# A change to a kernel

A Trainium2 kernel in raw Bass. Each change is traced through the code before it is run; then its result is given, and at the end why.

## The inputs

From the reference program:

~~~python
kernel_name = 'mk_metaformer_d2_conv_nhwc768_r4_4c4161'
~~~

The reference program's inputs, by name, type and shape:

~~~text
x: float32 [8, 16, 16, 192]
L0_conv_qkv_w: float32 [576, 192]
L0_conv_qkv_b: float32 [576]
L0_conv_proj_w: float32 [192, 192]
L0_conv_proj_b: float32 [192]
L0_conv_rel_pos_h: float32 [27, 16]
L0_conv_rel_pos_w: float32 [27, 16]
L0_ffn_in_weight: float32 [768, 192]
L0_ffn_in_bias: float32 [768]
L0_ffn_out_weight: float32 [768, 192]
L1_conv_w1: complex64 [4, 48, 48]
L1_conv_b1: complex64 [4, 48]
L1_conv_w2: complex64 [4, 48, 48]
L1_conv_b2: complex64 [4, 48]
L1_conv_Wb: float32 [192, 192]
L1_conv_bb: float32 [192]
L1_ffn_gate_w: float32 [8, 192]
L1_ffn_w1: float32 [8, 192, 768]
L1_ffn_b1: float32 [8, 768]
L1_ffn_w2: float32 [8, 768, 192]
L1_ffn_b2: float32 [8, 192]
~~~

## The kernel

This version passes the check below. Parts that the changes do not touch are left out, as marked.

~~~python
from contextlib import ExitStack
import concourse.bass as bass
from concourse import mybir
F32 = mybir.dt.float32
BF16 = mybir.dt.bfloat16
I32 = mybir.dt.int32
ALU = mybir.AluOpType
ACT = mybir.ActivationFunctionType
X = mybir.AxisListType.X
ds = bass.ds
P = 128
NIMG = 8
SIDE = 16
TOK = SIDE * SIDE
NTOK = NIMG * TOK
NT = NTOK // P
D = 192
C = 96
WS = 14
WIN = WS * WS
NH = 12
HD = 16
NPAIR = NH // 2
MAINC = WS * SIDE
EDGE = TOK - WIN
PAD0 = P
PAD1 = WIN - PAD0
KBLK = TOK + PAD1
KCOLS = PAD0 + NIMG * KBLK
HALF = 64
KROWS = HALF + 48
# ... lines 32 to 35 left out
HT = HID // P
FREQ = SIDE * (SIDE // 2 + 1)
FT = FREQ // 2
NE = 8
NTILE = 39
CAP = NTOK + P
FREE = NE * CAP
# ... lines 43 to 48 stand in the diff
MAX_AHEAD = 10
MAX_AT = [range(a, b) for a, b in ((10, 12), (12, 14), (14, 16), (16, 18), (18, 20), (20, 20),
                                   (0, 2), (2, 5), (5, 8), (8, 10))]
MAX_BANKS = (0, 1, 7)
SCORE_BANKS = (2, 3, 4)
LINKS = 31
# ... lines 55 to 60 stand in the diff
        def sb(name, shape, dt=F32, stack=ctx):
            return stack.enter_context(nc.sbuf_tensor(name, shape, dt))
        def sem(name):
            return ctx.enter_context(nc.semaphore(name))
        def dram(name, shape, dt=F32):
            return nc.dram_tensor(name, shape, dt, kind="Internal").ap()
        ps = ctx.enter_context(nc.psum_tensor("ps", [P, 8, 512], F32))
        q_d = [dram(f"q_d{k}", (D, NTOK), dt) for k, dt in enumerate((F32, BF16))]
        k_d = [dram(f"k_d{k}", (D, KCOLS), dt) for k, dt in enumerate((F32, BF16))]
        rel_d = [[dram(f"rel{r}_d{k}", (NH * WS, NTOK), dt) for r in "hw"] for k, dt in enumerate((F32, BF16))]
# ... lines 71 to 73 left out
        ident = sb("ident", [P, P])
        stat = sb("stat", [P, NT, 6])
        mv = sb("mv", [P, NT, 2])
        rstd = sb("rstd", [P, NT])
# ... lines 78 to 83 stand in the diff
        ka = sb("ka", [KROWS, 2, KCOLS], stack=att)
        kb = sb("kb", [KROWS, 2, KCOLS], BF16, stack=att)
        negm = sb("negm", [P, 2, 32], stack=att)
        nege = sb("nege", [P, 2, 8], stack=att)
# ... lines 88 to 109 stand in the diff
        ot = sb("ot", [P, 2, 512], stack=att)
        ott = sb("ott", [P, 512], stack=att)
        onr = sb("onr", [P, 512], stack=att)
# ... lines 113 to 186 left out
        carry4 = down("carry4", [1, 1])
# ... lines 188 to 197 stand in the diff
                 "a_x a_xf a_p1 a_y1 a_p2 a_y2 a_out moe_in xz "
                 "n_stat n_aggr n_var n_sd n_inv g_n g_t g_xt g_ps gchain g_exp g_both g_col g_rank g_run g_slot g_tab sc0 sc1 "
# ... lines 200 to 220 stand in the diff
                    copy(out_[:, :, 4 * WS * j:4 * WS * (j + 1)].rearrange("p b (r w) -> p r b w", r=4),
                         rows[:, :, 0:n].rearrange("p r (b w) -> p r b w", b=NIMG), "relh_ok")
                    copy(out_[:, :, MAINC + 8 * j:MAINC + 8 * (j + 1)].rearrange("p b (r w) -> p r b w", r=4),
                         rows[:, :, n:P].rearrange("p r (b w) -> p r b w", b=NIMG), "relh_ok")
                else:
                    cols = bank.rearrange("p (r b h) -> p r b h", r=4, b=NIMG)
                    full = out_[:, :, 0:MAINC].rearrange("p b (h w) -> p w b h", w=WS)
                    if j < 3:
                        copy(full[:, 4 * j:4 * j + 4], cols, "relw_ok")
# ... lines 230 to 237 stand in the diff
            return slice(e * HALF, e * HALF + AUG)
# ... lines 239 to 243 left out
        def _(sp):
            for name in from_one:
                sp.sem_inc(s[name], 1)
            def tokens(j):
                sp.dma_start(x[:, 4 * j:4 * j + 4, :], a["xp"].rearrange("t p d -> p t d")[:, 4 * j:4 * j + 4, :]
# ... lines 249 to 291 stand in the diff
                    r = e * HALF
                    sq = s[("lb" if low else "lf") + str(n)]
                    if queries_keys:
                        sp.dma_start(Q[r:r + HD, n, :], q_d[low][ds(HD * e + 2 * HD * p, HD), :]).then_inc(sq, 16)
                        sp.dma_start(K[r:r + HD, n, :], k_d[low][ds(HD * e + 2 * HD * p, HD), :]).then_inc(sq, 16)
                    if positions:
                        for kind in range(2):
                            sp.dma_start(Q[r + HD + WS * kind:r + HD + WS * (kind + 1), n, :],
                                         rel_d[low][kind][ds(WS * e + 2 * WS * p, WS), :]).then_inc(sq, 16)
            def max_rows(p, n):
                sp.wait_ge(s["m_row_ok"], 2 * p + 2)
                for e in range(2):
                    r = e * HALF + AUG - 1
                    row = qa[r:r + 1, n, :].rearrange("o (b t) -> o b t", b=NIMG)[:, :, 0:WIN]
                    sp.dma_start(row, mrow[8 * e:8 * e + 8, n, :]).then_inc(s["m_in"], 16)
                    row = qa[r:r + 1, n, :].rearrange("o (bp par t) -> o bp par t", bp=NIMG // 2, par=2)
# ... lines 308 to 338 stand in the diff
                    for e in range(2):
                        r = HALF * par + 32 * e
                        src = ot[r:r + HD, :, :].rearrange("p k t -> p (k t)").rearrange("p (bp t) -> p bp t", bp=4)
                        if to_dram:
                            dst = o_d[HD * e + 2 * HD * p:HD * e + 2 * HD * p + HD, :]
                        else:
                            first = HD * e + 2 * HD * p - C
# ... lines 346 to 424 left out
        def _(pool):
            done = [0]
            def alone(ins):
# ... lines 428 to 453 stand in the diff
            def late_op(ins):
                ins.then_inc(s["ones_ok"], 1)
# ... lines 456 to 462 stand in the diff
            late_op(nc.gpsimd.memset(xnp[:, :, :, BLK:], 1.0))
            nc.gpsimd.dma_start(wproj[0:C], a["wproj"][0:C]).then_inc(s["w2_in"], 16)
            nc.gpsimd.dma_start(wproj[C:C + 1], a["wproj"][C:C + 1]).then_inc(s["w2_in"], 16)
            for dst, name in ((wb, "wb"), (win, "win"), (wout, "wout"), (dft, "dft"), (idft, "idft"), (ab1, "ab1")):
                nc.gpsimd.dma_start(dst[:], a[name]).then_inc(s["w2_in"], 16)
            nc.gpsimd.dma_start(aw1[:], a["aw1"]).then_inc(s["w2_in"], 16)
            nc.gpsimd.dma_start(aw2[:], a["aw2"]).then_inc(s["w2_in"], 16)
            pool.wait_ge(s["w2_in"], 16 * 10)
# ... lines 471 to 518 left out
        def _(act):
            def copy(dst, src, done):
                nc.scalar.activation(dst, src, ACT.Copy).then_inc(s[done], 1)
# ... lines 522 to 525 left out
            act.wait_ge(s["spare_ok"], 1)
            prepare(ACT.Sqrt)
            parts = [0]
            def deviation(lo, hi):
# ... lines 530 to 559 stand in the diff
                        turn_max(p + 1, 1 - n)
                    act.wait_ge(s["t_ps"], 20 * p + tu + 1)
                    if tu < 4:
                        dst, src = pte[:, tu % 2, tu // 2, :], ps[:, SCORE_BANKS[tu % 3], 0:NIMG * EDGE]
                    else:
                        dst, src = pt[:, (tu - 4) % 8, :], ps[0:98, SCORE_BANKS[tu % 3], 0:2 * WIN]
                    nc.scalar.activation(dst, src, ACT.Exp).then_inc(s["t_exp"], 1)
            def turn_max(p, n):
                act.wait_ge(s["m_turned"], p + 1)
                nc.scalar.activation(mrow[:, n, :], ps[0:16, MAX_BANKS[2], 0:WIN], ACT.Copy).then_inc(s["m_row_ok"], 1)
# ... lines 570 to 577 stand in the diff
            exps(NPAIR - 2, 0, True)
            exps(NPAIR - 1, 1, False)
            def turned_tokens(group):
                act.wait_ge(s["t4"], 1 + group + 1)
                for c in range(2):
                    copy(xt[:, c, :], ps[:, c, :], "xt4_ok")
            def turned_hidden(group):
                act.wait_ge(s["t4"], 1 + group + 1)
# ... lines 586 to 676 left out
        def _(dve):
# ... lines 678 to 696 left out
            nc.vector.memset(spare[:], 1.0).then_inc(s["spare_ok"], 1)
# ... lines 698 to 704 left out
            def normal_image(u, t):
# ... lines 706 to 757 stand in the diff
                    e, b = mu % 2, mu // 2
                    dst = negm[0:98, n, 8 * e + b:8 * e + b + 17:16]
                    src = ps[0:98, MAX_BANKS[mu % 3], 0:2 * WIN].rearrange("p (q k) -> p q k", q=2)
                else:
                    e, hb = mu % 2, (mu - 16) // 2
                    dst = nege[:, n, 4 * e + 2 * hb:4 * e + 2 * hb + 2]
                    src = ps[:, MAX_BANKS[mu % 3], :].rearrange("p (q k) -> p q k", q=2)
                nc.vector.tensor_reduce(dst, src, X, ALU.max, negate=True).then_inc(s["m_red"], 1)
# ... lines 766 to 785 left out
            def pair(p, n):
# ... lines 787 to 793 left out
                for mu in range(MAX_AHEAD):
                    if p + 2 < NPAIR:
                        maxima(p + 2, n, mu)
# ... lines 797 to 807 stand in the diff
                pair(p, p % 2)
# ... lines 809 to 812 left out
            def onto_residual(t, bank, made, group_tile=None):
                xi = x[:, ds(t, 2), :]
                nc.vector.tensor_tensor(xi, xi, ps[:, bank, 0:2 * D].rearrange("p (k d) -> p k d", k=2), ALU.add
                                        ).then_inc(s["res"], 1)
# ... lines 817 to 1098 left out
        def _(pe):
            mm = nc.tensor.matmul
            def two(dst, lhs, rhs):
# ... lines 1102 to 1167 stand in the diff
                                      start=True, stop=True)
                        elif i < WS:
                            last = mm(dst, table, qi[:, :, i:MAINC:WS], start=True, stop=True)
# ... lines 1171 to 1178 stand in the diff
                    pe.wait_ge(s["m_row_ok"], 2 * p)
                if mu >= 3:
                    pe.wait_ge(s["m_red"], 20 * p + mu - 2)
# ... lines 1182 to 1261 left out
            def pair(p, n):
                first = p == 0
                for j in range(10):
# ... lines 1265 to 1270 left out
                    for mu in mus[:2]:
                        max_unit(whose, buf, mu)
# ... lines 1273 to 1279 stand in the diff
                    for mu in mus[2:]:
                        max_unit(whose, buf, mu)
# ... lines 1282 to 1299 stand in the diff
                pair(p, p % 2)
# ... lines 1301 to 1522 left out
def constants():
# ... lines 1524 to 1527 left out
    kconst = np.zeros((32, KCOLS), np.float32)
    def put(col, kh, kw, pens):
        kconst[kh, col] = 1
# ... lines 1531 to 1533 left out
        kconst[31, col] = 1
# ... lines 1535 to 1546 left out
    qconst = np.zeros((4, NIMG, TOK), np.float32)
    for i in range(3):
        qconst[i][:, win == i + 1] = BIG
    qconst = qconst.reshape(4, NTOK)
# ... lines 1551 to 1561 left out
    free_rows[:, D] = NTOK + np.arange(P)
# ... lines 1563 to 1568 stand in the diff
        "rev": np.broadcast_to(np.arange(NE, 0, -1, dtype=np.float32), (P, 4, NE)),
# ... lines 1570 to 1580 left out
def chunked(w, bias=None):
    import numpy as np
    n = w.shape[1]
    out = np.zeros((C + (bias is not None), 2, n), np.float32)
    out[:C] = w.reshape(2, C, n).transpose(1, 0, 2)
    if bias is not None:
        out[C, 1] = bias
    return out
def packed(w, b):
    import numpy as np
    cols = w.reshape(D, HT, P)
# ... lines 1592 to 1597 stand in the diff
    out = np.zeros((n * r, n * c), blocks.dtype)
    for i in range(n):
        out[i * r:(i + 1) * r, i * c:(i + 1) * c] = blocks[i]
    return out
def layout(v):
    import numpy as np
# ... lines 1604 to 1614 stand in the diff
    for n in range(4):
        first = HALF * (n % 2)
# ... lines 1617 to 1626 left out
        for part in range(2):
# ... lines 1628 to 1653 left out
~~~

## The check

Each version is built for the chip and then run in the instruction-level simulator with its race detector on. The run must end, and the outputs must be finite and agree with the reference within bounds. A version can fail by a data race, a semaphore race, a deadlock, NaN or inf, wrong values, a read of memory that it has not written, or a refusal by the build. The simulator fills memory that was never written with NaN and refuses most reads of bytes that still belong to an earlier tile.

## Change 1, to the kernel above

~~~diff
--- before.py
+++ after.py
@@ -43,6 +43,8 @@
 GROUPS = NT // 4
 DX = D + 4
 XB = 4
+FULL_Q, FULL_K, FULL_B, HALF_QK, HALF_B, WV = 0, P, 2 * P, 2 * P + C + C, 3 * P + C + C, 3 * P + 4 * C
+WQKV = WV + 3 * D
 W1W = HT * P + HT // 2 * P + HT
 BIG = -1.0e30
 DOWN, UP = 122144, 181376
@@ -55,6 +57,10 @@
 EARLY = 9
 INVERT_AT = 2
 TURN_AT = 6
+REL_BANKS = ((0, 1, 7, 4), (5, 6, 2, 3), (4, 2, 3, 5), (6, 4, 2, 3))
+VALUE_BANKS = ((2, 3), (5, 6))
+VALUES_AT = {1: 3, 4: 4, 7: 5}
+LAST_REL_AT = {10: 2, 15: 3}
 PRODUCT_AT = {3: 0, 4: 1, 6: 2, 8: 3}
 def metaformer(nc, a, out):
     with ExitStack() as ctx:
@@ -78,6 +84,7 @@
         spare = sb("spare", [1, 16])
         att = ExitStack()
         v_all = sb("v_all", [P, 2 * NIMG + NIMG + 1, D], stack=att)
+        bv = sb("bv", [P, D], stack=att)
         vp = sb("vp", [P, 2, 2 * NIMG + NIMG + 1, 2, 32], stack=att)
         qa = sb("qa", [KROWS, 2, NTOK], stack=att)
         qb = sb("qb", [KROWS, 2, NTOK], BF16, stack=att)
@@ -88,22 +95,20 @@
         mrow = sb("mrow", [16, 2, WIN], stack=att)
         erow = sb("erow", [8, 2, P], stack=att)
         pre = ExitStack()
-        qt = sb("qt", [C, 2, NTOK], stack=pre)
-        relh = sb("relh", [C, WS, 84], stack=pre)
-        relw = sb("relw", [C, WS, 84], stack=pre)
-        lowq = sb("lowq", [C, 2, NTOK], BF16, stack=pre)
-        rels = sb("rels", [84, 2, NTOK], stack=pre)
-        proj = ExitStack()
-        xn1 = sb("xn1", [P, 2, 2, D], stack=proj)
-        xt1 = sb("xt1", [C + 1, 2, 2, KBLK], stack=proj)
-        pad_x = sb("pad_x", [C + 1, 2, PAD0], stack=proj)
-        wqkv = sb("wqkv", [C + 1, 2, 3 * D], stack=proj)
-        kst = sb("kst", [C, 2, 2, KBLK], stack=proj)
-        kpad = sb("kpad", [C, 2, PAD0], stack=proj)
-        lowk = sb("lowk", [C, 2, 2, KBLK], BF16, stack=proj)
-        lowp = sb("lowp", [C, 2, PAD0], BF16, stack=proj)
-        proj.close()
-        lowr = sb("lowr", [84, 2, NTOK], BF16, stack=pre)
+        qt = sb("qt", [P, 2, NTOK], stack=pre)
+        lowq = sb("lowq", [P, 2, NTOK], BF16, stack=pre)
+        kst = sb("kst", [P, 2, 2, KBLK], stack=pre)
+        kpad = sb("kpad", [P, 2, PAD0], stack=pre)
+        lowk = sb("lowk", [P, 2, 2, KBLK], BF16, stack=pre)
+        lowp = sb("lowp", [P, 2, PAD0], BF16, stack=pre)
+        xn1 = sb("xn1", [P, 2, 2, D], stack=pre)
+        bqk = sb("bqk", [P, 6], stack=pre)
+        rel8 = sb("rel8", [P, 2, WS, 8 * WS], stack=pre)
+        rel4 = sb("rel4", [P, 2, WS, 4 * WS], stack=pre)
+        rels = sb("rels", [8 * WS, 2, NTOK], stack=pre)
+        xt1 = sb("xt1", [P, NIMG, 2, KBLK], stack=pre)
+        wqkv = sb("wqkv", [P, WQKV], stack=pre)
+        lowr = sb("lowr", [8 * WS, 2, NTOK], BF16, stack=pre)
         pre.close()
         pt = sb("pt", [98, 8, 2 * WIN], stack=att)
         pte = sb("pte", [P, 2, 2, NIMG * EDGE], stack=att)
@@ -188,10 +193,10 @@
         xtm = down("xtm", [C, 2, 512])
         xst = down("xst", [P, 2, 2, P])
         rows = [over_xh("rows0", [P, 4, DX])] + [ht_end(f"rows{k}", [P, 4, DX]) for k in (1, 2)] + [rows3]
-        names = ("spare_ok x_in0 x_in1 x_in2 x_in3 ident_in rel_in w1_in w2_in w3_in "
+        names = ("spare_ok x_in0 x_in1 x_in2 x_in3 ident_in b_in rel_in w1_in wv_in w2_in w3_in "
                  "stat_ok aggr_ok var_ok sd_ok rstd_ok ones_ok zero_ok "
-                 "n1 t1 xt1_ok q1_ps k1_ps v1_ps q1_ok k1_ok v1_ok k1_out0 k1_out1 q1_out kp_out "
-                 "rel_ps relh_ok relw_ok rel_out0 rel_out1 low_ok k1_low q1_low c_low0 c_low1 "
+                 "n1 t1 xt1_ok q1_ps k1_ps b1_ps v1_ps q1_ok k1_ok v1_ok k1_out0 k1_out1 q1_out kp_out "
+                 "rel_ps relh_ok relw_ok rel_out0 rel_out1 low_ok0 low_ok1 low_ok2 low_ok3 k1_low q1_low bks_ok pad_ok "
                  "const_in lb0 lb1 lf0 lf1 v_pair "
                  "m_ps m_red m_turned m_row_ok m_in t_ps t_exp pv o_zero o_tr o_rec o_nrm o_ok o_out o_last0 o_last1 "
                  "ao_in p_ps res n4 t4 xt4_ok h_ps h_ok f_ps "
@@ -200,21 +205,24 @@
                  "tchain free_in res_out0 res_out1 "
                  "xs_in0 xs_in1 xs_in2 xs_in3 e_t e_xt e_wc e_h e_g e_y e_yb e_place e_wd e_w e_ys added0 added1")
         s = {n: sem(n) for n in names.split()}
-        from_one = ("xt1_ok q1_ok k1_ok k1_low v1_ok t1 k1_out0 k1_out1 o_ok t_exp pv o_out res t4 f_ps "
+        from_one = ("o_ok t_exp pv o_out res t4 f_ps "
                     "a_x a_y2 a_out e_ys").split()
         block = ctx.enter_context(nc.Block())
         def rel_done(eng, r):
-            eng.wait_ge(s[("relh_ok", "relw_ok")[r % 2]], (8, 5)[r % 2] * (r // 2 + 1))
+            eng.wait_ge(s[("relh_ok", "relw_ok")[r % 2]], (8, 5, 16, 11)[r])
         def keys_stored(eng):
             for k in range(2):
-                eng.wait_ge(s[f"k1_out{k}"], 1 + 16 * 4 * (NIMG // 2))
+                eng.wait_ge(s[f"k1_out{k}"], 64 * (NIMG // 2))
             eng.wait_ge(s["kp_out"], 64)
+        def last_heads(i, keys=False):
+            first = HALF * ((i >= NIMG // 2) != keys)
+            return slice(first, first + HALF)
         def rel_copies(eng, copy, r):
             kind = r % 2
             out_ = rels[:, kind, :].rearrange("p (b t) -> p b t", b=NIMG)
             for j in range(4):
                 eng.wait_ge(s["rel_ps"], 4 * r + j + 1)
-                bank = ps[0:84, 4 * kind + j, :]
+                bank = ps[0:8 * WS, REL_BANKS[r][j], :]
                 if kind == 0:
                     rows = bank.rearrange("p (r x) -> p r x", r=4)
                     n = NIMG * WS
@@ -230,8 +238,29 @@
                     else:
                         copy(full[:, 12:14], cols[:, 0:2], "relw_ok")
                         copy(out_[:, :, MAINC:].rearrange("p b (h w) -> p w b h", w=2), cols[:, 2:4], "relw_ok")
-        def low_rows(n):
-            return (qb[:, n, :], qa[:, n, :]), (kb[:, n, :], ka[:, n, :])
+        def last_rel_copies(eng, copy, r):
+            kind = r % 2
+            eng.wait_ge(s[f"rel_out{kind}"], 32)
+            for j in range(4):
+                jj, g = j // 2, j % 2
+                out_ = rels[0:4 * WS, kind, g * NTOK // 2:(g + 1) * NTOK // 2].rearrange("p (b t) -> p b t", b=4)
+                eng.wait_ge(s["rel_ps"], 4 * r + j + 1)
+                bank = ps[0:4 * WS, REL_BANKS[r][j], :]
+                if kind == 0:
+                    rows = bank.rearrange("p (r x) -> p r x", r=8)
+                    n = 4 * WS
+                    copy(out_[:, :, 8 * WS * jj:8 * WS * (jj + 1)].rearrange("p b (r w) -> p r b w", r=8),
+                         rows[:, :, 0:n].rearrange("p r (b w) -> p r b w", b=4), "relh_ok")
+                    copy(out_[:, :, MAINC + 16 * jj:MAINC + 16 * (jj + 1)].rearrange("p b (r w) -> p r b w", r=8),
+                         rows[:, :, n:HALF].rearrange("p r (b w) -> p r b w", b=4), "relh_ok")
+                else:
+                    cols = bank.rearrange("p (r b h) -> p r b h", r=8, b=4)
+                    full = out_[:, :, 0:MAINC].rearrange("p b (h w) -> p w b h", w=WS)
+                    if jj == 0:
+                        copy(full[:, 0:8], cols, "relw_ok")
+                    else:
+                        copy(full[:, 8:14], cols[:, 0:6], "relw_ok")
+                        copy(out_[:, :, MAINC:].rearrange("p b (h w) -> p w b h", w=2), cols[:, 6:8], "relw_ok")
         def key_cols(b):
             return PAD0 + b * KBLK
         def head(e):
@@ -249,43 +278,33 @@
                              ).then_inc(s[f"x_in{j}"], 16)
             tokens(0)
             sp.dma_start(ident[:], a["ident"]).then_inc(s["ident_in"], 16)
-            sp.dma_start(wqkv[0:C], a["wqkv"][0:C]).then_inc(s["w1_in"], 16)
-            sp.dma_start(wqkv[C:C + 1], a["wqkv"][C:C + 1]).then_inc(s["w1_in"], 16)
+            sp.dma_start(wqkv[:, 0:WV], a["wqkv"][:, 0:WV]).then_inc(s["w1_in"], 16)
+            sp.dma_start(bqk[:, 0:4], a["bqk"]).then_inc(s["b_in"], 16)
             for j in range(1, 4):
                 tokens(j)
-            sp.dma_start(relh[:], a["relh"]).then_inc(s["rel_in"], 16)
-            sp.dma_start(relw[:], a["relw"]).then_inc(s["rel_in"], 16)
-            sp.wait_ge(s["zero_ok"], 8)
-            for n in range(2):
-                for e in range(2):
-                    sp.dma_start(qa[e * HALF + 44:e * HALF + 48, n, :], a["qconst"]).then_inc(s["const_in"], 16)
-                    sp.dma_start(ka[e * HALF + 16:e * HALF + 48, n, :], a["kconst"]).then_inc(s["const_in"], 16)
+            sp.dma_start(wqkv[:, WV:], a["wqkv"][:, WV:]).then_inc(s["wv_in"], 16)
+            sp.dma_start(bv[:], a["bv"].broadcast_to([P, D])).then_inc(s["b_in"], 16)
+            sp.dma_start(rel8[:], a["rel8"]).then_inc(s["rel_in"], 16)
+            sp.dma_start(rel4[:], a["rel4"]).then_inc(s["rel_in"], 16)
+            sp.wait_ge(s["pad_ok"], 8)
+            for low, pad in enumerate((kpad, lowp)):
+                sp.dma_start(k_d[low][0:P, 0:PAD0], pad[:, 0, :]).then_inc(s["kp_out"], 16)
+                sp.dma_start(k_d[low][P:D, 0:PAD0], pad[0:HALF, 1, :]).then_inc(s["kp_out"], 16)
+            for i in range(NIMG):
+                u = i % 2
+                cols = slice(PAD0 + i * KBLK, PAD0 + (i + 1) * KBLK)
+                sp.wait_ge(s["k1_low"], 2 * i + 2)
+                for low, src in enumerate((kst, lowk)):
+                    sp.dma_start(k_d[low][0:P, cols], src[:, u, 0, :]).then_inc(s[f"k1_out{u}"], 16)
+                    sp.dma_start(k_d[low][P:D, cols], src[last_heads(i, True), u, 1, :]).then_inc(s[f"k1_out{u}"], 16)
             sp.dma_start(xs_d[FREE:, :], a["free_rows"]).then_inc(s["free_in"], 16)
-            with sp.Fori(0, NIMG // 2) as it:
-                for u in range(2):
-                    sp.wait_ge(s["k1_low"], 1 + 2 * it + u + 1)
-                    for gq in range(2):
-                        sp.dma_start(k_d[0][gq * C:(gq + 1) * C, ds(PAD0 + KBLK * u + it * (2 * KBLK), KBLK)],
-                                     kst[:, u, gq, :]).then_inc(s[f"k1_out{u}"], 16)
-                        sp.dma_start(k_d[1][gq * C:(gq + 1) * C, ds(PAD0 + KBLK * u + it * (2 * KBLK), KBLK)],
-                                     lowk[:, u, gq, :]).then_inc(s[f"k1_out{u}"], 16)
-            sp.wait_ge(s["q1_ok"], 1 + NIMG)
-            for gq in range(2):
-                sp.dma_start(q_d[0][gq * C:(gq + 1) * C, :], qt[:, gq, :]).then_inc(s["q1_out"], 16)
-            sp.wait_ge(s["q1_low"], 1)
-            for gq in range(2):
-                sp.dma_start(q_d[1][gq * C:(gq + 1) * C, :], lowq[:, gq, :]).then_inc(s["q1_out"], 16)
-            sp.wait_ge(s["k1_ok"], 1 + NIMG + 1)
-            sp.wait_ge(s["k1_low"], 1 + NIMG + 1)
-            for gq in range(2):
-                sp.dma_start(k_d[0][gq * C:(gq + 1) * C, 0:PAD0], kpad[:, gq, :]).then_inc(s["kp_out"], 16)
-                sp.dma_start(k_d[1][gq * C:(gq + 1) * C, 0:PAD0], lowp[:, gq, :]).then_inc(s["kp_out"], 16)
             def store_rels(r):
-                gq, kind = r // 2, r % 2
+                kind, rows = r % 2, (slice(0, 8 * WS), slice(8 * WS, 12 * WS))[r // 2]
+                n = rows.stop - rows.start
                 rel_done(sp, r)
-                sp.dma_start(rel_d[0][kind][gq * 84:(gq + 1) * 84, :], rels[:, kind, :]).then_inc(s[f"rel_out{kind}"], 16)
-                sp.wait_ge(s["low_ok"], r + 1)
-                sp.dma_start(rel_d[1][kind][gq * 84:(gq + 1) * 84, :], lowr[:, kind, :]).then_inc(s[f"rel_out{kind}"], 16)
+                sp.dma_start(rel_d[0][kind][rows, :], rels[0:n, kind, :]).then_inc(s[f"rel_out{kind}"], 16)
+                sp.wait_ge(s[f"low_ok{r}"], 1)
+                sp.dma_start(rel_d[1][kind][rows, :], lowr[0:n, kind, :]).then_inc(s[f"rel_out{kind}"], 16)
             def load_pair(p, n, low, queries_keys=True, positions=True):
                 Q, K = (qb, kb) if low else (qa, ka)
                 for e in range(2):
@@ -308,31 +327,29 @@
                     sp.dma_start(row[:, :, :, WIN:],
                                  erow[4 * e:4 * e + 4, n, :].rearrange("p (par t) -> p par t", par=2)[:, :, 4:]
                                  ).then_inc(s["m_in"], 16)
-            store_rels(0)
             keys_stored(sp)
-            sp.wait_ge(s["q1_out"], 64)
-            sp.wait_ge(s["c_low0"], 2)
-            sp.wait_ge(s["c_low1"], 2)
+            sp.wait_ge(s["q1_out"], 16 * 2 * NIMG)
             load_pair(0, 0, 1, positions=False)
             load_pair(0, 0, 0, positions=False)
-            sp.wait_ge(s["low_ok"], 2)
-            for e in range(2):
-                for kind in range(2):
+            for kind in range(2):
+                sp.wait_ge(s[f"low_ok{kind}"], 1)
+                for e in range(2):
                     first = e * HALF + HD + WS * kind
                     sp.dma_start(qb[first:first + WS, 0, :], lowr[WS * e:WS * e + WS, kind, :]
                                  ).then_inc(s["lb0"], 16)
+            store_rels(0)
             store_rels(1)
             for k in range(2):
                 sp.wait_ge(s[f"rel_out{k}"], 32)
+            load_pair(1, 1, 1)
             load_pair(0, 0, 0, queries_keys=False)
-            load_pair(1, 1, 1)
+            max_rows(0, 0)
             store_rels(2)
-            max_rows(0, 0)
             store_rels(3)
             load_pair(1, 1, 0)
+            load_pair(2, 0, 1)
             for k in range(2):
                 sp.wait_ge(s[f"rel_out{k}"], 64)
-            load_pair(2, 0, 1)
             def store_outputs(p, to_dram):
                 sp.wait_ge(s["o_ok"], 1 + 2 * p + 2)
                 for par in range(2):
@@ -428,26 +445,39 @@
                 ins.then_inc(s["zero_ok"], 1)
                 done[0] += 1
                 pool.wait_ge(s["zero_ok"], done[0])
-            alone(nc.gpsimd.memset(xt1[:], 0.0))
-            alone(nc.gpsimd.memset(pad_x[:], 0.0))
-            alone(nc.gpsimd.memset(xt1[C:C + 1, :, :, :], 1.0))
-            alone(nc.gpsimd.memset(pad_x[C:C + 1, :, :], 1.0))
+            alone(nc.gpsimd.memset(xt1[:, :, :, TOK:], 0.0))
+            alone(nc.gpsimd.memset(v_all[:, 3 * NIMG, :], 0.0))
             alone(nc.gpsimd.memset(vp[:, :, :, :, HD:], 1.0))
             for n in range(2):
-                alone(nc.gpsimd.memset(ka[:, n, :], 0.0))
-            alone(nc.gpsimd.memset(qa[:], 0.0))
-            pool.wait_ge(s["const_in"], 16 * 8)
-            for k, (dst, src) in enumerate(low_rows(0)):
-                nc.gpsimd.tensor_copy(dst, src).then_inc(s["c_low0"], 1)
-                pool.wait_ge(s["c_low0"], k + 1)
+                for e in range(2):
+                    nc.gpsimd.dma_start(qa[e * HALF + 44:e * HALF + 48, n, :], a["qconst"]).then_inc(s["const_in"], 16)
+                    nc.gpsimd.dma_start(ka[e * HALF + 16:e * HALF + 48, n, :], a["kconst"]).then_inc(s["const_in"], 16)
+                    nc.gpsimd.dma_start(qb[e * HALF + 44:e * HALF + 48, n, :], a["qconst_low"].bitcast(BF16)
+                                        ).then_inc(s["const_in"], 16)
+                    nc.gpsimd.dma_start(kb[e * HALF + 16:e * HALF + 48, n, :], a["kconst_low"].bitcast(BF16)
+                                        ).then_inc(s["const_in"], 16)
+            for i in range(0, NIMG, 2):
+                cols = slice(i * TOK, (i + 2) * TOK)
+                pool.wait_ge(s["q1_low"], 2 * i + 4)
+                for low, src in enumerate((qt, lowq)):
+                    nc.gpsimd.dma_start(q_d[low][0:P, cols], src[:, 0, cols]).then_inc(s["q1_out"], 16)
+                    nc.gpsimd.dma_start(q_d[low][P:D, cols], src[last_heads(i), 1, cols]).then_inc(s["q1_out"], 16)
             def values(p, nbuf):
                 for lo, hi, rows in ((0, 2 * NIMG, 98), (2 * NIMG, 3 * NIMG + 1, P)):
-                    nc.gpsimd.tensor_copy(
+                    nc.gpsimd.tensor_tensor(
                         vp[0:rows, nbuf, lo:hi, :, 0:HD],
-                        v_all[0:rows, lo:hi, ds(p * 32, 32)].rearrange("p k (e d) -> p k e d", e=2)
+                        v_all[0:rows, lo:hi, ds(p * 32, 32)].rearrange("p k (e d) -> p k e d", e=2),
+                        bv[0:rows, ds(p * 32, 32)].rearrange("p (e d) -> p e d", e=2).unsqueeze(1).broadcast_to(
+                            [rows, hi - lo, 2, HD]), ALU.add
                     ).then_inc(s["v_pair"], 1)
                     pool.wait_ge(s["v_pair"], p * 2 + (1 if lo == 0 else 2))
-            pool.wait_ge(s["v1_ok"], 1 + 2 * NIMG + 1)
+            for r in (2, 3):
+                rel_done(pool, r)
+                pool.wait_ge(s["lb0"], 128)
+                pool.wait_ge(s[f"rel_out{r % 2}"], 32)
+                nc.gpsimd.tensor_copy(lowr[0:4 * WS, r % 2, :], rels[0:4 * WS, r % 2, :]).then_inc(s[f"low_ok{r}"], 1)
+            pool.wait_ge(s["b_in"], 32)
+            pool.wait_ge(s["v1_ok"], 2 * NIMG)
             values(0, 0)
             values(1, 1)
             lates = [0]
@@ -456,7 +486,7 @@
                 lates[0] += 1
                 pool.wait_ge(s["ones_ok"], lates[0])
             keys_stored(pool)
-            pool.wait_ge(s["q1_out"], 64)
+            pool.wait_ge(s["q1_out"], 16 * 2 * NIMG)
             for k in range(2):
                 pool.wait_ge(s[f"rel_out{k}"], 64)
             late_op(nc.gpsimd.memset(ao[C:C + 1, :, :], 1.0))
@@ -530,30 +560,39 @@
                 parts[0] += 1
                 act.wait_ge(s["var_ok"], parts[0])
                 nc.scalar.activation(rstd[:, lo:hi], rstd[:, lo:hi], ACT.Sqrt).then_inc(s["sd_ok"], 1)
-            act.wait_ge(s["zero_ok"], 4)
             deviation(0, 4)
-            def turned_image(i, u):
-                act.wait_ge(s["t1"], 1 + i + 1)
-                copy(xt1[0:C, u, :, 0:TOK], ps[0:C, u, :].rearrange("p (c t) -> p c t", c=2), "xt1_ok")
-            def queries(i, u, first):
+            def turned_image(i):
+                act.wait_ge(s["t1"], i + 1)
+                copy(xt1[:, i, :, 0:TOK], ps[:, i % 2, :].rearrange("p (c t) -> p c t", c=2), "xt1_ok")
+            def queries(i):
+                cols = slice(i * TOK, (i + 1) * TOK)
+                rows = last_heads(i)
                 act.wait_ge(s["q1_ps"], i + 1)
-                copy(qt[:, :, ds(first, TOK)], ps[0:C, 2, :].rearrange("p (g t) -> p g t", g=2), "q1_ok")
-            turned_image(0, 0)
+                nc.scalar.activation(qt[:, 0, cols], ps[:, 2 + 3 * (i % 2), 0:TOK], ACT.Identity, bias=bqk[:, 0:1]
+                                     ).then_inc(s["q1_ok"], 1)
+                act.wait_ge(s["b1_ps"], i + 1)
+                nc.scalar.activation(qt[rows, 1, cols], ps[rows, 3 + 3 * (i % 2), 0:TOK], ACT.Identity,
+                                     bias=bqk[rows, 1:2]).then_inc(s["q1_ok"], 1)
+                act.wait_ge(s["q1_ok"], 2 * i + 2)
+                copy(lowq[:, 0, cols], qt[:, 0, cols], "q1_low")
+                copy(lowq[rows, 1, cols], qt[rows, 1, cols], "q1_low")
+            act.wait_ge(s["b_in"], 16)
+            turned_image(0)
             deviation(4, NT)
-            with act.Fori(0, NIMG // 2 - 1) as it:
-                for u in range(2):
-                    turned_image(2 * it + u + 1, 1 - u)
-                    queries(2 * it + u, u, u * TOK + it * (2 * TOK))
-            turned_image(NIMG - 1, 1)
-            act.wait_ge(s["const_in"], 16 * 8)
-            low = low_rows(1)
-            copy(*low[0], "c_low1")
-            queries(NIMG - 2, 0, (NIMG - 2) * TOK)
-            copy(*low[1], "c_low1")
-            queries(NIMG - 1, 1, (NIMG - 1) * TOK)
-            act.wait_ge(s["q1_ok"], 1 + NIMG)
-            nc.scalar.activation(lowq[:], qt[:], ACT.Copy).then_inc(s["q1_low"], 1)
+            for i in range(NIMG):
+                if i + 1 < NIMG:
+                    turned_image(i + 1)
+                queries(i)
+            def image_values(i):
+                a_, b_ = VALUE_BANKS[i % 2]
+                act.wait_ge(s["v1_ps"], i + 1)
+                copy(v_all[0:98, 2 * i:2 * i + 2, :], ps[0:98, a_:b_ + 1, 0:D], "v1_ok")
+                copy(v_all[:, 2 * NIMG + i, :], ps[:, a_, D:2 * D], "v1_ok")
+            image_values(0)
             rel_copies(act, copy, 1)
+            for i in range(1, 6):
+                image_values(i)
+            last_rel_copies(act, copy, 3)
             def exps(p, n, more):
                 for tu in range(20):
                     if tu == 2 * TURN_AT and more:
@@ -570,8 +609,8 @@
                 nc.scalar.activation(erow[:, n, :], ps[0:8, MAX_BANKS[2], 2 * P:3 * P], ACT.Copy).then_inc(s["m_row_ok"], 1)
             prepare(ACT.Exp)
             turn_max(0, 0)
-            act.wait_ge(s["rel_out1"], 32)
-            rel_copies(act, copy, 3)
+            for i in (6, 7):
+                image_values(i)
             with act.Fori(0, NPAIR // 2 - 1) as it:
                 for n in range(2):
                     exps(2 * it + n, n, True)
@@ -706,52 +745,46 @@
                 for k in range(2):
                     normal(xn1[:, u, k:k + 1, :], t + k).then_inc(s["n1"], 1)
             normal_image(0, 0)
+            dve.wait_ge(s["b_in"], 16)
+            nc.vector.tensor_scalar(bqk[:, 4:6], bqk[:, 2:4], HD ** -0.5, None, ALU.mult).then_inc(s["bks_ok"], 1)
             normal_image(1, 2)
+            dve.wait_ge(s["bks_ok"], 1)
+            for q in range(2):
+                bias = bqk[:, 4 + q:5 + q]
+                nc.vector.tensor_copy(kpad[:, q, :], bias.broadcast_to([P, PAD0])).then_inc(s["pad_ok"], 1)
+                nc.vector.tensor_copy(lowp[:, q, :], bias.broadcast_to([P, PAD0])).then_inc(s["pad_ok"], 1)
+                for dst in (kst, lowk):
+                    nc.vector.tensor_copy(dst[:, :, q, TOK:], bias.unsqueeze(2).broadcast_to([P, 2, PAD1])
+                                          ).then_inc(s["pad_ok"], 1)
+            dve.wait_ge(s["pad_ok"], 8)
             for j in range(1, 4):
                 first_stats(j)
             variances(1, 4, NT, 1e-6)
             inv_std(4, NT)
-            def keys_values(i, u, outs, t2):
+            def keys(i, u):
+                rows = last_heads(i, True)
                 dve.wait_ge(s["k1_ps"], i + 1)
-                dve.wait_ge(s[f"k1_out{u}"], 1 + outs)
-                nc.vector.tensor_scalar(kst[:, u, :, :], ps[0:C, 3:5, 0:KBLK], HD ** -0.5, None, ALU.mult
-                                        ).then_inc(s["k1_ok"], 1)
-                dve.wait_ge(s["k1_ok"], 1 + i + 1)
-                nc.vector.tensor_copy(lowk[:, u], kst[:, u]).then_inc(s["k1_low"], 1)
-                dve.wait_ge(s["v1_ps"], t2 + 1)
-                nc.vector.tensor_copy(v_all[0:98, ds(t2, 2), :],
-                                      ps[0:98, 5, 0:2 * D].rearrange("p (k d) -> p k d", k=2)).then_inc(s["v1_ok"], 1)
-                dve.wait_ge(s["v1_ps"], t2 + 2)
-                nc.vector.tensor_copy(v_all[:, ds(i + 2 * NIMG, 1), :], ps[:, 6:7, 0:D]).then_inc(s["v1_ok"], 1)
-            with dve.Fori(0, NIMG // 2 - 1) as it:
-                for u in range(2):
-                    dve.wait_ge(s["t1"], 1 + 2 * it + u + 1)
-                    normal_image(u, it * 4 + 2 * u + 4)
-                    keys_values(2 * it + u, u, it * 64, it * 4 + 2 * u)
-            for i in (NIMG - 2, NIMG - 1):
-                keys_values(i, i % 2, 64 * (NIMG // 2 - 1), 2 * i)
-            dve.wait_ge(s["k1_ps"], NIMG + 1)
-            nc.vector.tensor_scalar(kpad[:], ps[0:C, 3, 0:2 * PAD0].rearrange("p (g t) -> p g t", g=2), HD ** -0.5, None,
-                                    ALU.mult).then_inc(s["k1_ok"], 1)
-            dve.wait_ge(s["k1_ok"], 1 + NIMG + 1)
-            nc.vector.tensor_copy(lowp[:], kpad[:]).then_inc(s["k1_low"], 1)
-            dve.wait_ge(s["v1_ps"], 2 * NIMG + 1)
-            nc.vector.tensor_copy(v_all[:, 3 * NIMG, :], ps[:, 5, 0:D]).then_inc(s["v1_ok"], 1)
+                if i >= 2:
+                    dve.wait_ge(s[f"k1_out{u}"], 64 * (i // 2))
+                nc.vector.tensor_scalar(kst[:, u, 0, 0:TOK], ps[:, 4 + 3 * u, 0:TOK], bqk[:, 2:3], HD ** -0.5,
+                                        ALU.add, ALU.mult).then_inc(s["k1_ok"], 1)
+                dve.wait_ge(s["b1_ps"], i + 1)
+                nc.vector.tensor_scalar(kst[rows, u, 1, 0:TOK], ps[rows, 3 + 3 * u, 0:TOK], bqk[rows, 3:4], HD ** -0.5,
+                                        ALU.add, ALU.mult).then_inc(s["k1_ok"], 1)
+                dve.wait_ge(s["k1_ok"], 2 * i + 2)
+                nc.vector.tensor_copy(lowk[:, u, 0, 0:TOK], kst[:, u, 0, 0:TOK]).then_inc(s["k1_low"], 1)
+                nc.vector.tensor_copy(lowk[rows, u, 1, 0:TOK], kst[rows, u, 1, 0:TOK]).then_inc(s["k1_low"], 1)
+            for i in range(NIMG):
+                if i + 2 < NIMG:
+                    dve.wait_ge(s["t1"], i + 1)
+                    normal_image(i % 2, 2 * i + 4)
+                keys(i, i % 2)
             def copy(dst, src, done):
                 nc.vector.tensor_copy(dst, src).then_inc(s[done], 1)
-            def relative(r):
-                if r % 2 == 0:
-                    if r >= 2:
-                        dve.wait_ge(s["rel_out0"], 32)
-                    rel_copies(dve, copy, r)
+            rel_copies(dve, copy, 0)
+            for r in range(2):
                 rel_done(dve, r)
-                if r >= 2:
-                    dve.wait_ge(s[f"rel_out{r % 2}"], 32)
-                if r >= 2:
-                    dve.wait_ge(s["lb0"], 128)
-                copy(lowr[:, r % 2, :], rels[:, r % 2, :], "low_ok")
-            for r in range(3):
-                relative(r)
+                copy(lowr[:, r, :], rels[:, r, :], f"low_ok{r}")
             def maxima(p, n, mu):
                 dve.wait_ge(s["m_ps"], 20 * p + mu + 1)
                 if mu < 16:
@@ -797,11 +830,12 @@
                     step = mu - MAX_AHEAD + 4
                     if step >= 0:
                         sums_out(p, 0, step)
-            nc.vector.memset(onr[:], 0.0).then_inc(s["o_zero"], 1)
             for mu in range(20):
                 maxima(0, 0, mu)
+                if LAST_REL_AT.get(mu) == 2:
+                    last_rel_copies(dve, copy, 2)
+            nc.vector.memset(onr[:], 0.0).then_inc(s["o_zero"], 1)
             dve.wait_ge(s["o_zero"], 1)
-            relative(3)
             for mu in range(MAX_AHEAD):
                 maxima(1, 1, mu)
             for p in range(NPAIR):
@@ -1102,66 +1136,65 @@
                 mm(dst, lhs(0)[0:C], rhs(0)[0:C], start=True, stop=False)
                 return mm(dst, lhs(1), rhs(1), start=False, stop=True)
             pe.wait_ge(s["ident_in"], 16)
-            pe.wait_ge(s["zero_ok"], 4)
-            def turn_image(i, u, first=False):
+            def turn_image(i):
                 pe.wait_ge(s["n1"], 2 * i + 2)
-                if not first:
-                    pe.wait_ge(s["xt1_ok"], i)
+                if i >= 2:
+                    pe.wait_ge(s["xt1_ok"], i - 1)
                 for k in range(2):
                     for c in range(2):
-                        last = nc.tensor.transpose(ps[0:C, u, c * TOK + k * P:c * TOK + (k + 1) * P],
-                                                   xn1[:, u, k, c * C:(c + 1) * C], ident[:])
+                        last = nc.tensor.transpose(ps[:, i % 2, c * TOK + k * P:c * TOK + (k + 1) * P],
+                                                   xn1[:, i % 2, k, HALF * c:HALF * c + P], ident[:])
                 last.then_inc(s["t1"], 1)
-            def project_image(i, u):
-                pe.wait_ge(s["xt1_ok"], 1 + i + 1)
-                pe.wait_ge(s["q1_ok"], 1 + i)
-                for gq in range(2):
-                    last = two(ps[0:C, 2, gq * TOK:(gq + 1) * TOK], lambda c: wqkv[:, c, gq * C:(gq + 1) * C],
-                               lambda c: xt1[:, u, c, 0:TOK])
-                last.then_inc(s["q1_ps"], 1)
-                pe.wait_ge(s["k1_ok"], 1 + i)
-                for gq in range(2):
-                    last = two(ps[0:C, 3 + gq, 0:KBLK], lambda c: wqkv[:, c, D + gq * C:D + (gq + 1) * C],
-                               lambda c: xt1[:, u, c, :])
-                last.then_inc(s["k1_ps"], 1)
-                pe.wait_ge(s["v1_ok"], 1 + 2 * i)
-                for k in range(2):
-                    last = two(ps[0:98, 5, k * D:(k + 1) * D], lambda c: xt1[:, u, c, 98 * k:98 * k + 98],
-                               lambda c: wqkv[:, c, 2 * D:])
+            def halves(q):
+                return slice(HALF * q, HALF * q + HALF)
+            def project_image(i):
+                pe.wait_ge(s["xt1_ok"], i + 1)
+                if i >= 2:
+                    pe.wait_ge(s["q1_ok"], 2 * (i - 1))
+                    pe.wait_ge(s["k1_ok"], 2 * (i - 1))
+                bank = 2 + 3 * (i % 2)
+                part = HALF * (i >= NIMG // 2)
+                xt_ = xt1[:, i, :, 0:TOK]
+                queries, both, keys = (ps[:, bank + m, 0:TOK] for m in range(3))
+                mm(queries, wqkv[:, FULL_Q:FULL_Q + P], xt_[:, 1], start=True, stop=False)
+                mm(keys, wqkv[:, FULL_K:FULL_K + P], xt_[:, 0], start=True, stop=False)
+                mm(both, wqkv[:, FULL_B + part:FULL_B + part + P], xt_[:, 1], start=True, stop=False)
+                mm(queries, wqkv[halves(0), HALF_QK:HALF_QK + P], xt_[halves(0), 0], start=False, stop=True
+                   ).then_inc(s["q1_ps"], 1)
+                mm(keys, wqkv[halves(1), HALF_QK:HALF_QK + P], xt_[halves(1), 1], start=False, stop=True
+                   ).then_inc(s["k1_ps"], 1)
+                mm(both, wqkv[halves(0), HALF_B + part:HALF_B + part + P], xt_[halves(0), 0], start=False, stop=True
+                   ).then_inc(s["b1_ps"], 1)
+            def image_values(i):
+                if i >= 2:
+                    pe.wait_ge(s["v1_ok"], 2 * (i - 1))
+                banks = VALUE_BANKS[i % 2]
+                out_ = [ps[0:98, banks[q], 0:D] for q in range(2)] + [ps[:, banks[0], D:2 * D]]
+                cols = [slice(98 * q, 98 * q + 98) for q in range(2)] + [slice(WIN, KBLK)]
+                for m, q in enumerate((0, 1, 0)):
+                    mm(out_[m], xt1[:, i, 1 - q, cols[m]], wqkv[:, WV + q * D:WV + (q + 1) * D], start=True, stop=False)
+                for m, q in enumerate((0, 1, 0)):
+                    last = mm(out_[m], xt1[halves(q), i, q, cols[m]], wqkv[halves(q), WV + 2 * D:WV + 3 * D],
+                              start=False, stop=True)
                 last.then_inc(s["v1_ps"], 1)
-                two(ps[:, 6, 0:D], lambda c: xt1[:, u, c, WIN:KBLK], lambda c: wqkv[:, c, 2 * D:]
-                    ).then_inc(s["v1_ps"], 1)
-            turn_image(0, 0, first=True)
-            pe.wait_ge(s["w1_in"], 32)
-            with pe.Fori(0, NIMG // 2 - 1) as it:
-                for u in range(2):
-                    turn_image(2 * it + u + 1, 1 - u)
-                    project_image(2 * it + u, u)
-            turn_image(NIMG - 1, 1)
-            for i in (NIMG - 2, NIMG - 1):
-                project_image(i, i % 2)
-            pe.wait_ge(s["k1_ok"], 1 + NIMG)
-            for gq in range(2):
-                last = two(ps[0:C, 3, gq * PAD0:(gq + 1) * PAD0], lambda c: wqkv[:, c, D + gq * C:D + (gq + 1) * C],
-                           lambda c: pad_x[:, c, :])
-            last.then_inc(s["k1_ps"], 1)
-            pe.wait_ge(s["v1_ok"], 1 + 2 * NIMG)
-            two(ps[:, 5, 0:D], lambda c: pad_x[:, c, :], lambda c: wqkv[:, c, 2 * D:]).then_inc(s["v1_ps"], 1)
-            pe.wait_ge(s["rel_in"], 32)
-            pe.wait_ge(s["q1_ok"], 1 + NIMG)
-            pe.wait_ge(s["k1_ok"], 1 + NIMG + 1)
-            pe.wait_ge(s["v1_ok"], 1 + 2 * NIMG + 1)
+            turn_image(0)
+            pe.wait_ge(s["w1_in"], 16)
+            for i in range(NIMG):
+                if i + 1 < NIMG:
+                    turn_image(i + 1)
+                project_image(i)
+            pe.wait_ge(s["zero_ok"], 1)
+            pe.wait_ge(s["wv_in"], 16)
+            pe.wait_ge(s["q1_ok"], 2 * (NIMG - 1))
+            image_values(0)
             def relative(r):
-                gq, kind = r // 2, r % 2
-                qi = qt[:, gq, :].rearrange("p (b t) -> p b t", b=NIMG)
+                kind = r % 2
+                qi = qt[:, 0, :].rearrange("p (b t) -> p b t", b=NIMG)
                 for j in range(4):
-                    bank = 4 * kind + j
-                    if r >= 2:
-                        rel_done(pe, r - 2)
                     for q in range(4):
                         i = 4 * j + q
-                        table = (relw if kind else relh)[:, i % WS, :]
-                        dst = ps[0:84, bank, q * P:(q + 1) * P]
+                        table = rel8[:, kind, i % WS, :]
+                        dst = ps[0:8 * WS, REL_BANKS[r][j], q * P:(q + 1) * P]
                         if kind == 0:
                             mm(dst[:, 0:NIMG * WS], table, qi[:, :, WS * i:WS * i + WS], start=True, stop=True)
                             last = mm(dst[:, NIMG * WS:P], table, qi[:, :, MAINC + 2 * i:MAINC + 2 * i + 2],
@@ -1171,8 +1204,34 @@
                         else:
                             last = mm(dst, table, qi[:, :, MAINC + i - WS:TOK:2], start=True, stop=True)
                     last.then_inc(s["rel_ps"], 1)
-            for r in range(3):
-                relative(r)
+            def last_relative(r):
+                kind = r % 2
+                for jj in range(2):
+                    for q in range(8):
+                        i = 8 * jj + q
+                        for g in range(2):
+                            table = rel4[halves(g), kind, i % WS, :]
+                            qi = qt[halves(g), 1, g * NTOK // 2:(g + 1) * NTOK // 2].rearrange("p (b t) -> p b t", b=4)
+                            dst = ps[0:4 * WS, REL_BANKS[r][2 * jj + g], q * HALF:(q + 1) * HALF]
+                            if kind == 0:
+                                mm(dst[:, 0:4 * WS], table, qi[:, :, WS * i:WS * i + WS], start=True, stop=True)
+                                last = mm(dst[:, 4 * WS:HALF], table, qi[:, :, MAINC + 2 * i:MAINC + 2 * i + 2],
+                                          start=True, stop=True)
+                            elif i < WS:
+                                last = mm(dst, table, qi[:, :, i:MAINC:WS], start=True, stop=True)
+                            else:
+                                last = mm(dst, table, qi[:, :, MAINC + i - WS:TOK:2], start=True, stop=True)
+                            if q == 7:
+                                last.then_inc(s["rel_ps"], 1)
+            pe.wait_ge(s["rel_in"], 32)
+            pe.wait_ge(s["q1_ok"], 2 * NIMG)
+            pe.wait_ge(s["k1_ok"], 2 * NIMG)
+            relative(0)
+            pe.wait_ge(s["v1_ok"], 2)
+            relative(1)
+            rel_done(pe, 1)
+            image_values(1)
+            image_values(2)
             def max_unit(p, n, mu):
                 bank = MAX_BANKS[mu % 3]
                 if mu == 2:
@@ -1273,7 +1332,6 @@
                     if j == 0:
                         if not first:
                             product(p - 1, 1 - n, 4)
-                        pe.wait_ge(s["v_pair"], 2 * p + 2)
                         pe.wait_ge(s[f"lf{n}"], 128 * (p // 2 + 1))
                         pe.wait_ge(s["m_in"], 64 * p + 64)
                     score_units(p, n, j)
@@ -1282,18 +1340,27 @@
                     if j in PRODUCT_AT:
                         if PRODUCT_AT[j] == 0:
                             pe.wait_ge(s["o_tr"], 2 * p)
+                            pe.wait_ge(s["v_pair"], 2 * p + 2)
                         product(p, n, PRODUCT_AT[j])
-            pe.wait_ge(s["const_in"], 16 * 8)
+            rel_done(pe, 0)
+            pe.wait_ge(s["const_in"], 16 * 16)
             pe.wait_ge(s["lb0"], 128)
-            for r in (1, 2):
-                rel_done(pe, r)
             for mu in range(20):
                 max_unit(0, 0, mu)
+                if mu in VALUES_AT:
+                    image_values(VALUES_AT[mu])
+                if mu in LAST_REL_AT:
+                    r = LAST_REL_AT[mu]
+                    if r == 2:
+                        pe.wait_ge(s["v1_ok"], 12)
+                    else:
+                        rel_done(pe, 2)
+                    last_relative(r)
             max_turn(0, 0)
-            pe.wait_ge(s["m_row_ok"], 2)
-            relative(3)
+            rel_done(pe, 3)
+            for i in (6, 7):
+                image_values(i)
             pe.wait_ge(s["lb1"], 128)
-            rel_done(pe, 3)
             for mu in range(MAX_AHEAD):
                 max_unit(1, 1, mu)
             for p in range(NPAIR):
@@ -1563,6 +1630,7 @@
     return {
         "ident": np.eye(P, dtype=np.float32),
         "kconst": kconst, "qconst": qconst,
+        "kconst_low": low_words(kconst), "qconst_low": low_words(qconst),
         "dft": dft.reshape(2, P, 2 * FREQ).transpose(1, 0, 2),
         "idft": idft.reshape(2, FT, 2, TOK).transpose(1, 0, 2, 3),
         "tri": np.triu(np.ones((P, P), np.float32), 1),
@@ -1592,6 +1660,10 @@
     full = [cols[64:, m] if m % 2 == 0 else cols[:P, m] for m in range(HT)]
     half = [np.concatenate([cols[:64, m], cols[P:, m + 1]]) for m in range(0, HT, 2)]
     return np.concatenate(full + half + [b.reshape(HT, P).T], 1)
+def low_words(z):
+    import numpy as np
+    bits = (np.ascontiguousarray(z, np.float32).view(np.uint32) >> 16).astype(np.uint16)
+    return bits.view(np.int32)
 def diagonal(blocks):
     import numpy as np
     n, r, c = blocks.shape
@@ -1604,11 +1676,20 @@
     order = window_order()
     arr = dict(constants())
     arr["xp"] = v["x"].reshape(NIMG, TOK, D)[:, order].reshape(NT, P, D)
-    arr["wqkv"] = chunked(v["L0_conv_qkv_w"].T, v["L0_conv_qkv_b"])
+    wt, qkv_b = v["L0_conv_qkv_w"].T, v["L0_conv_qkv_b"]
+    wq, wk, wv = wt[:, 0:D], wt[:, D:2 * D], wt[:, 2 * D:]
+    both = np.concatenate([wq[:, P:], wk[:, P:], wq[:, P:]], 1)
+    arr["wqkv"] = np.concatenate(
+        [wq[64:, :P], wk[:P, :P], both[64:], np.concatenate([wq[:64, :P], wk[P:, :P]]),
+         np.concatenate([both[:64], np.zeros((64, D), np.float32)]),
+         wv[64:], wv[:P], np.concatenate([wv[:64], wv[P:]])], 1)
+    arr["bqk"] = np.stack([part for b in (qkv_b[0:D], qkv_b[D:2 * D]) for part in (b[:P], np.tile(b[P:], 2))], 1)
+    arr["bv"] = qkv_b[2 * D:].reshape(1, D)
     arr["wproj"] = chunked(v["L0_conv_proj_w"].T, v["L0_conv_proj_b"])
-    for name, key in (("relh", "L0_conv_rel_pos_h"), ("relw", "L0_conv_rel_pos_w")):
-        tab = v[key]
-        arr[name] = np.stack([diagonal(np.stack([tab[i + WS - 1 - np.arange(WS)].T] * 6)) for i in range(WS)], 1)
+    tabs = [[tab[i + WS - 1 - np.arange(WS)].T for i in range(WS)]
+            for tab in (v["L0_conv_rel_pos_h"], v["L0_conv_rel_pos_w"])]
+    arr["rel8"] = np.stack([np.stack([diagonal(np.stack([t] * 8)) for t in ts], 1) for ts in tabs], 1)
+    arr["rel4"] = np.stack([np.stack([np.tile(diagonal(np.stack([t] * 4)), (2, 1)) for t in ts], 1) for ts in tabs], 1)
     arr["win"] = packed(v["L0_ffn_in_weight"].T, v["L0_ffn_in_bias"])
     arr["wout"] = v["L0_ffn_out_weight"].reshape(HT, P, D).transpose(1, 0, 2)
     arr["wb"] = np.zeros((P, 2, D), np.float32)
~~~

### Trace

1. The hunks, in order.
- Constants: `FULL_Q`..`WV`, `WQKV`, `REL_BANKS`, `VALUE_BANKS`, `VALUES_AT`, `LAST_REL_AT`.
- Buffers: `bv` is new; the `pre` buffers become 128 partitions wide; `xt1` holds all eight images; `relh`/`relw` become `rel8`/`rel4`; `pad_x` goes.
- Semaphores: `b_in`, `wv_in`, `b1_ps`, `bks_ok`, `pad_ok` and `low_ok0..3` are new; `c_low0/1` go; `from_one` shrinks.
- Helpers: `rel_done` counts, `last_heads`, `last_rel_copies`.
- SP: new load list, unrolled key stores, reordered `store_rels`.
- Pool: constants by DMA, query stores, values with bias, `lowr` copies for r = 2, 3.
- ACT: queries with bias, `image_values`, relative copies.
- DVE: pads from bias, `keys`, `lowr` for r = 0, 1, part of the maxima.
- PE: packed projections, `image_values`, `relative`, `last_relative`, the max-unit interleave.
- Host: `low_words`, `bqk`, `bv`, `rel8`, `rel4`.

2. Weight layout. The widths are 128, 128, 192 (`both`), 128, 192 and 3·192. They start at 0, 128, 256, 448, 576 and 768, and `HALF_B` = 3·128+192 = 576 and `WV` = 3·128+384 = 768 agree. `both` is [q, k, q], so part 0 gives q on rows 0–63 and k on 64–127; part 64 swaps them. `last_heads(i)` gives queries 0:64 for i < 4 and 64:128 after; keys get the opposite. These match.

3. Transposed input. c = 0 turns columns 0–127 and c = 1 columns 64–191. The queries take `xt_[:, 1]` with wq[64:], then rows 0–63 of c = 0 with wq[:64]. The keys take c = 0 with wk[:128], then rows 64–127 of c = 1, which are columns 128–191, with wk[128:]. The sums are complete, and each group starts in its own bank.

4. Reused semaphore totals.
- `k1_out{u}`: four DMAs per image give 64. `keys` waits for 64·(i//2) and the next stores wait for `k1_low`, so rounds are separated.
- `q1_out`: four groups of four DMAs make 256 = 16·2·8.
- `const_in`: 2·2·4 = 16 DMAs, waited at 16·16.
- `lb0`: four key/query DMAs plus four from `lowr` make 128.
- `rel_done`: 8, then 8 more, for relh; 5, then 2·(1+2) = 6 more, for relw. This gives (8, 5, 16, 11).

5. The new `b_in`. SP issues `sp.dma_start(bqk[:, 0:4], a["bqk"]).then_inc(s["b_in"], 16)`, then `tokens(1..3)` and the `WV` part of `wqkv`, then `sp.dma_start(bv[:], ...).then_inc(s["b_in"], 16)`. No SP wait stands between them; the first printed one after is `sp.wait_ge(s["pad_ok"], 8)`.
The readers are `act.wait_ge(s["b_in"], 16)` before the biased activations, `dve.wait_ge(s["b_in"], 16)` before `bqk[:, 2:4]` is scaled, and `pool.wait_ge(s["b_in"], 32)`.
Can 16 arrive without `bqk` having landed? Both DMAs may be in flight, and the total over them is 32. The Trainium skill's DMA page states that up to 16 engines post their +1 independently, and that two in-flight DMAs sharing one semaphore can satisfy the earlier threshold with the later one's increments. It also says completion is not FIFO per issuing engine. So sharing the SP queue does not close this.
The wait for 16 can therefore be met by increments of `bqk`, of `bv`, or a mixture. The Pool's wait for 32 is a full total and is sound; the ACT and DVE waits are not. The neighbouring loads differ: `x_in0..3` are separate, and `w1_in` and `wv_in` are split for the two parts of `wqkv`.

6. The consequence. If `bv` fills the count, DVE reads `bqk[:, 2:4]` and ACT reads `bqk[:, 0:1]` before they are written. On a usual schedule the small earlier DMA lands first and the values come out right, so the visible fault is the ambiguous wait itself.

7. PSUM during projection. Even images use banks 2, 3, 4; odd ones 5, 6, 7. `project_image(i)` waits for `q1_ok` and `k1_ok` at 2·(i−1), which means image i−2 is copied. For i = 7 both waits are at 12, so image 5 is out. Banks 0 and 1 hold the turned images, guarded by `xt1_ok`. In bank 3 ACT and DVE read different 64-row halves, hence different quadrants.

8. The step from projection to values. PE waits for `zero_ok`, for `wv_in` and for `q1_ok` at 2·7 = 14, then runs `image_values(0)` into `VALUE_BANKS[0]` = (2, 3), writing `ps[0:98, 3, 0:192]`.
Who last read bank 3? Image 6: ACT takes rows 64:128, and `q1_ok` = 14 covers that. DVE in `keys(6)` reads `ps[rows, 3 + 3 * u, 0:TOK]` with u = 0 and rows 0:64, and signals it by `k1_ok` reaching 14. PE has seen only `k1_ok` ≥ 12.
Does another path order it? ACT's `queries(6)` waits only on PE's `q1_ps` and `b1_ps` and on its own `q1_ok`. `n1` for image 7 is produced before `keys(5)`. `zero_ok` and `wv_in` come early, from Pool and SP. None follows `keys(6)`. The wait for `k1_ok` at 2·NIMG comes only after `image_values(0)`. This is a write against an unordered read in the same bank and quadrants: a second fault, a data race.

9. The remaining bank reuse, briefly. `relative(0)` uses 0, 1, 7, 4 after `q1_ok` and `k1_ok` reach 16. `relative(1)` uses 5, 6, 2, 3 after `v1_ok` ≥ 2. `image_values(1)` and `(2)` follow `rel_done(pe, 1)`. `last_relative(2)` uses 4, 2, 3, 5 after `v1_ok` ≥ 12 (images 0–5) and `rel_done(pe, 0)`. `last_relative(3)` uses 6, 4, 2, 3 after `rel_done(pe, 2)`. These close.

10. `lowr` reuse. DVE writes r = 0, 1; Pool rewrites rows 0:56 for r = 2, 3 after `lb0` ≥ 128 and `rel_out` ≥ 32, so the earlier DMA readers are done. `low_ok0..3` give each copy its own count.

11. Weighing. Two faults stand. The `b_in` wait at 16 is reached first, before the first keys and queries, and its ambiguity is present on every schedule, since nothing holds back `bv`. The bank 3 race comes later, at the first value projection, and would be what is reported if same-queue DMAs were taken as ordered. The forecast is a semaphore race on `b_in`, with the bank 3 data race as the alternative.

Verdict before the run: it fails with a semaphore race (chance of passing: 5 in 100).

### Result

The version failed with a semaphore race.

~~~text
SemaphoreRace: Activation (I-1613) waits for semaphore $106 b_in >= 16, which can be met by SP (I-162) (incremented it to 16) and also by SP (I-167) (incremented it to 32): on hardware the wait may pass after either.
~~~

## Trying a fix

Step 5 found this: in the message, Activation I-1613 is ACT's `b_in` wait for 16, and SP I-162 and I-167 load `bqk` and `bv`. `bv` needs its own semaphore. Step 8's bank 3 race is mended too, as is a likely bank 2 overlap after `image_values(6)`.

~~~diff
--- before.py
+++ after.py
@@ -194,5 +194,5 @@
         xst = down("xst", [P, 2, 2, P])
         rows = [over_xh("rows0", [P, 4, DX])] + [ht_end(f"rows{k}", [P, 4, DX]) for k in (1, 2)] + [rows3]
-        names = ("spare_ok x_in0 x_in1 x_in2 x_in3 ident_in b_in rel_in w1_in wv_in w2_in w3_in "
+        names = ("spare_ok x_in0 x_in1 x_in2 x_in3 ident_in b_in bv_in rel_in w1_in wv_in w2_in w3_in "
                  "stat_ok aggr_ok var_ok sd_ok rstd_ok ones_ok zero_ok "
                  "n1 t1 xt1_ok q1_ps k1_ps b1_ps v1_ps q1_ok k1_ok v1_ok k1_out0 k1_out1 q1_out kp_out "
@@ -284,5 +284,5 @@
                 tokens(j)
             sp.dma_start(wqkv[:, WV:], a["wqkv"][:, WV:]).then_inc(s["wv_in"], 16)
-            sp.dma_start(bv[:], a["bv"].broadcast_to([P, D])).then_inc(s["b_in"], 16)
+            sp.dma_start(bv[:], a["bv"].broadcast_to([P, D])).then_inc(s["bv_in"], 16)
             sp.dma_start(rel8[:], a["rel8"]).then_inc(s["rel_in"], 16)
             sp.dma_start(rel4[:], a["rel4"]).then_inc(s["rel_in"], 16)
@@ -477,5 +477,5 @@
                 pool.wait_ge(s[f"rel_out{r % 2}"], 32)
                 nc.gpsimd.tensor_copy(lowr[0:4 * WS, r % 2, :], rels[0:4 * WS, r % 2, :]).then_inc(s[f"low_ok{r}"], 1)
-            pool.wait_ge(s["b_in"], 32)
+            pool.wait_ge(s["bv_in"], 16)
             pool.wait_ge(s["v1_ok"], 2 * NIMG)
             values(0, 0)
@@ -1187,4 +1187,5 @@
             pe.wait_ge(s["wv_in"], 16)
             pe.wait_ge(s["q1_ok"], 2 * (NIMG - 1))
+            pe.wait_ge(s["k1_ok"], 2 * (NIMG - 1))
             image_values(0)
             def relative(r):
@@ -1361,4 +1362,5 @@
             for i in (6, 7):
                 image_values(i)
+            pe.wait_ge(s["v1_ok"], 2 * NIMG)
             pe.wait_ge(s["lb1"], 128)
             for mu in range(MAX_AHEAD):
~~~

Each bias wait now has one producer. `k1_ok` at 14 orders `keys(6)` before the bank 3 write. `v1_ok` at 16 orders ACT's last value copies before the first scores, since `v_pair` is now awaited only before the first product; left-out lines may already cover this. Neither added wait closes a cycle: DVE and ACT reach those counts from work PE has already issued. The names total 127. The remaining risk is a hidden race or wrong value elsewhere in this large change. Chance of passing: 77 in 100.

The patched version stopped with an error in the simulator.

~~~text
RuntimeError: I-4434: start=True matmul into ps clears the has_written bits of its PSUM bank on partitions 0-127 while an accumulation group is still open there (no stop=True yet): that group's next start=False matmul would overwrite its partial sums instead of accumulating
~~~

### A second try, on top of the first

The `b_in` race is gone; another fault, which it had hidden, now shows. The message gives I-4434 and partitions 0-127, but no bank; the code fits it in PE's `image_values`. Its first loop opens three groups with `start=True, stop=False`. `out_[0]` and `out_[2]` are both in `banks[0]`, at columns 0:D and D:2D. The start for m=2, on all 128 partitions, clears the whole bank's bits while the group of m=0 is open. The second loop's `start=False` matmul for m=0 would then overwrite its first partial sum. The change's two separate loops set this off. One repair is to finish m=0 before m=2 starts; one loop running both matmuls per output does so. `project_image` also holds three groups open, but in three banks, so it stays.

~~~diff
--- before.py
+++ after.py
@@ -1174,5 +1174,4 @@
                 for m, q in enumerate((0, 1, 0)):
                     mm(out_[m], xt1[:, i, 1 - q, cols[m]], wqkv[:, WV + q * D:WV + (q + 1) * D], start=True, stop=False)
-                for m, q in enumerate((0, 1, 0)):
                     last = mm(out_[m], xt1[halves(q), i, q, cols[m]], wqkv[halves(q), WV + 2 * D:WV + 3 * D],
                               start=False, stop=True)
~~~

Each value group now closes before the next start in its bank. The start for m=2 clears only bits there, so the finished sum of m=0 keeps its data for ACT. Operands, banks and the single `v1_ps` increment on the last matmul are unchanged, so no wait count moves. The relative tables use complete single matmuls, and the interleaved value and maximum units use different banks. The risk left is a later race or mismatch that this early stop still hid. Chance of passing: 80 in 100.

The patched version passed the check.

The passing run confirms that no race on `b_in` or open group in a shared bank is left to report; the patched version was not run on a chip. The patch cures both faults. The added `k1_ok` wait was not tested alone. The `v1_ok` wait at `2 * NIMG` rests on a guess at left-out score lines and may be more order than needed: it gives up the overlap of ACT's last value copies with PE's first `max_unit(1, 1, mu)`.

## Why change 1 failed

A wait below the total of the increments that may be in flight names no particular load when those left out are ordered neither after the wait nor after the increments that the wait counts. A chip is exposed too: the Trainium skill's DMA page says engines post their increments independently and that a later DMA's increments can fill an earlier DMA's count while data is still stale. ACT or DVE could then read `bqk` before it has landed (not run). The old kernel had no `b_in`: its biases came in as a row of `wqkv`, and PE waited for 32 on `w1_in`, the full total of its two loads.

The second fault has its own rule, from the skill's PSUM page: a start clears the written-bits of the whole bank on the quadrants it writes, whichever columns it names, and a later accumulating matmul overwrites where the bit is clear. The old `two` closed each sum before the next start.

The trace in hindsight. Step 5 decided the first result, with the right cause. Step 8's fault, the bank 3 race, holds by the code, but no run showed it; the patched version adds `pe.wait_ge(s["k1_ok"], 2 * (NIMG - 1))`.

Step 1's "the `pre` buffers become 128 partitions wide" is false for `rels` and `lowr`: 8·14 = 112.

Step 11's "Two faults stand" is false; the open group in `image_values` was missed, and the run of the first try showed it. Step 8 looked at that function's banks but only for earlier readers, not for two sums in one bank.

Step 9's "These close" leaves out the first scores. The change moves the `v_pair` wait from j = 0 to the first product, and with it went the printed order between ACT's copy of image 6 out of bank 2 and the scores. Whether a left-out line supplies that order is not shown.

To carry over. When a change adds loads that share a semaphore, compare each wait with the total of all increments that may be in flight. An increment left out of the count is safe only when it is ordered after the wait, or after the increments that the wait counts. When it packs several sums into one PSUM bank on the same quadrants, check that no start there clears the bits of a sum that still has an accumulating matmul to come.
